# A change to a kernel

A Trainium2 kernel in raw Bass. Each change is traced through the code before it is run; then its result is given, and at the end why.

## The inputs

The reference program's inputs, by name, type and shape:

~~~text
x: float32 [16, 256, 128]
ctx_512: float32 [16, 64, 64]
L0_attn_qkv_w: float32 [128, 384]
L0_attn_qkv_b: float32 [384]
L0_attn_out_w: float32 [128, 128]
L0_attn_out_b: float32 [128]
L0_xattn_Wk: float32 [128, 128]
L0_xattn_bk: float32 [128]
L0_xattn_Wq: float32 [128, 128]
L0_xattn_bq: float32 [128]
L0_xattn_Wv: float32 [128, 128]
L0_xattn_bv: float32 [128]
L0_xattn_Wck: float32 [64, 128]
L0_xattn_bck: float32 [128]
L0_xattn_Wcq: float32 [128, 128]
L0_xattn_bcq: float32 [128]
L0_xattn_Wcv: float32 [64, 128]
L0_xattn_bcv: float32 [128]
L0_xattn_Wp: float32 [128, 128]
L0_xattn_bp: float32 [128]
L0_ffn_gate_w: float32 [128, 4]
L0_ffn_gate_b: float32 [4]
L0_ffn_dp_w1: float32 [128, 64]
L0_ffn_dp_b1: float32 [64]
L0_ffn_dp_w2: float32 [64, 1]
L0_ffn_dp_b2: float32 [1]
L0_ffn_ew1: float32 [4, 128, 256]
L0_ffn_eb1: float32 [4, 256]
L0_ffn_ew2: float32 [4, 256, 128]
L0_ffn_eb2: float32 [4, 128]
L1_attn_Wqkv: float32 [384, 128]
L1_attn_bqkv: float32 [384]
L1_attn_Wgate: float32 [128, 128]
L1_attn_bgate: float32 [128]
L1_attn_Wout: float32 [128, 128]
L1_attn_bout: float32 [128]
L1_attn_pos_bias: float32 [68, 16]
L1_attn_offsets: int32 [68]
L1_xattn_Wq: float32 [128, 128]
L1_xattn_Wkv: float32 [256, 64]
L1_xattn_Wo: float32 [128, 128]
L1_ffn_Wg: float32 [128, 8]
L1_ffn_gamma: float32 [8, 128]
L1_ffn_beta: float32 [8, 128]
L1_ffn_W1: float32 [8, 128, 512]
L1_ffn_b1: float32 [8, 512]
L1_ffn_W2: float32 [8, 512, 128]
L1_ffn_b2: float32 [8, 128]
L2_attn_Wqkv_w: float32 [384, 128]
L2_attn_Wqkv_b: float32 [384]
L2_attn_out_w: float32 [128, 128]
L2_attn_out_b: float32 [128]
L2_xattn_Wq: float32 [128, 128]
L2_xattn_bq: float32 [128]
L2_xattn_Wk: float32 [64, 128]
L2_xattn_bk: float32 [128]
L2_xattn_Wv: float32 [64, 128]
L2_xattn_bv: float32 [128]
L2_xattn_Wo: float32 [128, 128]
L2_xattn_bo: float32 [128]
L2_ffn_g1: float32 [128]
L2_ffn_w_qkv: float32 [128, 384]
L2_ffn_w_o: float32 [128, 128]
L2_ffn_g2: float32 [128]
L2_ffn_w_router: float32 [128, 8]
L2_ffn_w1: float32 [8, 128, 256]
L2_ffn_w2: float32 [8, 256, 128]
L3_attn_w_qkv: float32 [384, 128]
L3_attn_w_proj: float32 [128, 128]
L3_attn_b_proj: float32 [128]
L3_xattn_Wq: float32 [128, 1024]
L3_xattn_Wk: float32 [64, 1024]
L3_xattn_Wv: float32 [64, 1024]
L3_xattn_Wo: float32 [1024, 128]
L3_xattn_bo: float32 [128]
L3_ffn_keys: float32 [16, 128]
L3_ffn_w1: float32 [16, 512, 128]
L3_ffn_b1: float32 [16, 512]
L3_ffn_w2: float32 [16, 128, 512]
L3_ffn_b2: float32 [16, 128]
L3_ffn_rw: float32 [16, 128]
L3_ffn_rb: float32 [16]
~~~

## The kernel

This version passes the check below. Parts that the changes do not touch are left out, as marked.

~~~python
import concourse.bass as bass
from concourse import mybir
from contextlib import ExitStack
import numpy as np
F32 = mybir.dt.float32
BF16 = mybir.dt.bfloat16
I32 = mybir.dt.int32
ALU = mybir.AluOpType
ACT = mybir.ActivationFunctionType
AX = mybir.AxisListType
NCH = 8
START, STOP = 0, 12
RS8 = float(8 ** -0.5)
NEG = -1e30
class Tok:
    def __init__(self, sem=None, val=0):
        self.sem, self.val, self.used = sem, val, False
class Queues:
    def __init__(self, nc, ctx):
        self.nc, self.ctx = nc, ctx
        self.q = {k: [] for k in ("pe", "act", "dve", "pool", "sp")}
        self.nsem = 0
        self.dsems = []
        self.new_phase()
    def sem(self, name):
        self.nsem += 1
        return self.ctx.enter_context(self.nc.semaphore(f"{name}{self.nsem}"))
    def new_phase(self):
        self.sems = {k: self.sem("s_" + k) for k in ("pe", "act", "dve", "pool")}
# ... lines 30 to 32 left out
        def walk(w):
            if isinstance(w, Tok):
                w.used = True
                flat.append(w)
            elif w is not None:
                for v in w:
                    walk(v)
# ... lines 40 to 42 left out
    def count(self):
        n = {}
        for eng in ("pe", "act", "dve", "pool"):
            for fn, waits, t in self.q[eng]:
                if t is not None and t.used:
                    n[t.sem.name] = n.get(t.sem.name, 0) + 1
                    t.val = n[t.sem.name]
    def emit(self, eng, e):
        seen = {}
        for fn, waits, t in self.q[eng]:
            need = {}
            for w in waits:
                if seen.get(w.sem.name, 0) < w.val and need.get(w.sem.name, (None, 0))[1] < w.val:
                    need[w.sem.name] = (w.sem, w.val)
            for n, (s, v) in need.items():
                e.wait_ge(s, v)
                seen[n] = v
            ins = fn(e)
            if t is not None and t.used:
                ins.then_inc(t.sem, 1)
class Slot:
    def __init__(self, ap):
        self.ap, self.rel, self.held = ap, [], False
    def take(self):
        assert not self.held
        self.held = True
        return self.rel
    def free(self, *toks):
        self.held = False
        self.rel = list(toks)
class Ring:
    def __init__(self, slots):
        self.slots, self.n, self.line = slots, 0, []
    def take(self):
        s = self.slots[self.n % len(self.slots)]
        self.n += 1
        return s, list(s.take())
def free_slot(*rings):
    me = object()
    for r in rings:
        r.line.append(me)
    while any(r.line[0] is not me or r.slots[r.n % len(r.slots)].held for r in rings):
        yield
    for r in rings:
        r.line.pop(0)
class Turn:
    def __init__(self):
        self.held, self.line = False, []
    def enter(self):
        me = object()
        self.line.append(me)
        while self.held or self.line[0] is not me:
            yield
        self.line.pop(0)
        self.held = True
    def leave(self):
        self.held = False
class DSem:
    def __init__(self, Q, name):
        self.Q, self.sem, self.n = Q, Q.sem(name), 0
        Q.dsems.append(self)
    def dma(self, waits, out, in_, eng="sp"):
        self.n += 16
        sem = self.sem
        self.Q.add(eng, waits, lambda e: e.dma_start(out, in_).then_inc(sem, 16)).used = False
        t = Tok(self.sem, self.n)
        return t
def run_pipeline(gens, skew):
    at = [i * skew for i in range(len(gens))] if isinstance(skew, int) else skew
    live, nxt, t = [], 0, 0
    while live or nxt < len(gens):
        while nxt < len(gens) and t >= at[nxt]:
            live.append(gens[nxt])
            nxt += 1
# ... lines 117 to 122 left out
def program(nc, A, out, stop=12):
    ctx = ExitStack()
    with ctx:
        Q = Queues(nc, ctx)
        def sb(name, shape, dt=F32):
            return ctx.enter_context(nc.sbuf_tensor(name, shape, dt))
        def mm(w, o, l, r, s=True, t=True):
            return Q.add("pe", w, lambda e: e.matmul(o, l, r, start=s, stop=t))
        def tr(w, o, i, idn):
            return Q.add("pe", w, lambda e: e.transpose(o, i, idn))
        def act(w, o, i, f=ACT.Copy, scale=1.0, bias=0.0):
            return Q.add("act", w, lambda e: e.activation(o, i, f, bias=bias, scale=scale))
        def tt(w, o, a, b, op, eng="dve"):
            return Q.add(eng, w, lambda e: e.tensor_tensor(o, a, b, op))
        def ts(w, o, a, s1, s2, op0, op1=None, eng="dve"):
            if op1 is None:
                return Q.add(eng, w, lambda e: e.tensor_scalar(o, a, s1, None, op0))
            return Q.add(eng, w, lambda e: e.tensor_scalar(o, a, s1, s2, op0, op1))
        def stt(w, o, a, s, b, op0, op1):
            return Q.add("dve", w, lambda e: e.scalar_tensor_tensor(out=o, in0=a, scalar=s, in1=b, op0=op0, op1=op1))
        def red(w, o, i, op):
            return Q.add("dve", w, lambda e: e.tensor_reduce(o, i, axis=AX.X, op=op))
        def cp(w, o, i, eng="dve"):
            return Q.add(eng, w, lambda e: e.tensor_copy(o, i))
        def ms(w, o, v, eng="pool"):
            return Q.add(eng, w, lambda e: e.memset(o, v))
        def rcp(w, o, i):
            return Q.add("dve", w, lambda e: e.reciprocal(o, i))
        X = sb("X", [128, 32, 128])
        XT = sb("XT", [128, 4096])
# ... lines 153 to 155 left out
        PS = ctx.enter_context(nc.psum_tensor("ps", [128, 8, 512], F32))
        bank = [Slot(PS[:, i, :]) for i in range(8)]
        class Banks:
            def __init__(self, groups):
                self.groups, self.n = groups, 0
            def take(self):
                g = self.groups[self.n % len(self.groups)]
                self.n += 1
                w = [list(bank[i].take()) for i in g]
                ap = PS[:, g[0]:g[0] + len(g), :]
                class H:
                    pass
                h = H()
                h.ap = ap if len(g) > 1 else PS[:, g[0], :]
                def free(*toks):
                    for i in g:
                        bank[i].free(*toks)
                h.free = free
                return h, w
        MX = Banks([[0], [1]])
        ST = Banks([[2, 3], [4, 5]])
        PV = Banks([[6]])
        PJ = Banks([[7]])
        UP = Banks([[0], [1], [2], [3]])
        DN = Banks([[4], [5]])
        s_const = DSem(Q, "d_const")
        WB = sb("WB", [128, 4352])
# ... lines 183 to 200 left out
        KS = [sb(f"KS{i}", [128, 16, 512], BF16) for i in range(2)]
        QS = [sb(f"QS{i}", [128, 8, 512], BF16) for i in range(2)]
        VA = [sb(f"VA{i}", [128, 64, 9]) for i in range(2)]
# ... lines 204 to 216 left out
        EXPS = Turn()
        QX = Slot(sb("QX", [128, 8, 512], BF16))
# ... lines 219 to 229 left out
        def ring(name, n, shape, dt=F32):
            return Ring([Slot(sb(f"{name}{i}", shape, dt)) for i in range(n)])
        FF = ring("FF", 2, [128, 512])
        GG = ring("GG", 1, [128, 512])
        HH = ring("HH", 3, [128, 3, 512], BF16)
        M3 = ring("M3", 2, [128, 16, 4])
        MB = ring("MB", 2, [128, 2, 32], BF16)
        MT = ring("MT", 2, [32, 256], BF16)
        TV = ring("TV", 1, [128, 512])
        bank[6].rel = [ms(None, PS[:, 6, :], 0.0, eng="dve")]
        PT = ring("PT", 4, [128, 1024])
        RC = ring("RC", 2, [128, 32])
        OO = ring("OO", 2, [128, 2, 128])
        OC = ring("OC", 1, [128, 2, 128])
        OT = ring("OT", 2, [128, 512])
        RR = ring("RR", 2, [128, 4, 128])
        BS = ring("BS", 2, [128, 4, 6])
        MV = ring("MV", 2, [128, 4, 2])
        RSD = ring("RSD", 2, [128, 4])
        BIG = sb("BIG", [128, 10520])
        QSLOT = (0, 0, 0, 1, 1, 2)
        KSLOT = (0, 1, 2, 0, 1, 0)
        def split3(src, ts_, w):
            hh, wh = HH.take()
            t1 = act([ts_, wh], hh.ap[:, 0, 0:w], src[:, 0:w])
            t2 = tt([ts_, t1], src[:, 0:w], src[:, 0:w], hh.ap[:, 0, 0:w], ALU.subtract, eng="pool")
            t3 = act(t2, hh.ap[:, 1, 0:w], src[:, 0:w])
            t4 = tt([t2, t3], hh.ap[:, 2, 0:w], src[:, 0:w], hh.ap[:, 1, 0:w], ALU.subtract, eng="pool")
            return hh, [t1, t3, t4], t4
        def stack_q(hh, ht, slot, wslot):
            t = None
            for par in range(2):
                for s in range(6):
                    t = slot.ds.dma([ht, wslot], slot.ap[48 * par + 8 * s:48 * par + 8 * s + 8, :, :],
                                    hh.ap[64 * par:64 * par + 64, QSLOT[s], :])
            return t
        def stack_k(hh, ht, slot, wslot):
            t = None
            for par in range(2):
                for s in range(6):
                    t = slot.ds.dma([ht, wslot], slot.ap[48 * par + 8 * s:48 * par + 8 * s + 8, 8 * par:8 * par + 8, :],
                                    hh.ap[64 * par:64 * par + 64, KSLOT[s], :])
            return t
# ... lines 273 to 295 left out
        def neg_max(m, tm, mb, wm, order):
            for qt in range(2):
                if order == "self":
                    v = m.ap[:, :, qt:qt + 1].rearrange("p (a b) o -> p a (b o)", a=2)
                else:
                    v = m.ap[:, :, qt:qt + 1].rearrange("p (b a) o -> p a (b o)", a=2)
                o = mb.ap[:, qt, :].rearrange("p (a s b) -> p a s b", a=2, s=2)
                t1 = ts([tm, wm], o[:, :, 0, :], v, -1.0, None, ALU.mult)
                t2 = stt([t1], o[:, :, 1, :], v, -1.0, o[:, :, 0, :], ALU.mult, ALU.subtract)
            m.free(t2)
            return t2
        def max_rows(mb, t2):
            pj, wp = PJ.take()
            pb = pj.ap.bitcast(BF16)
            for qt in range(2):
                t3 = tr([t2, wp, t_idb], pb[0:32, 128 * qt:128 * qt + 128], mb.ap[:, qt, :], idb[:, :])
            mb.free(t3)
            mt, wt = MT.take()
            t4 = cp([t3, wt], mt.ap[:, :], pb[0:32, 0:256])
            pj.free(t4)
            return mt, t4
        def shift_rows(mb, t2, qslot, bb):
            mt, t4 = max_rows(mb, t2)
            t5 = qslot.dm[bb].dma([t4], qslot.ap[96:100, :, 256 * bb:256 * bb + 256], mt.ap[:, :])
            mt.free(t5)
            return t5
# ... lines 322 to 340 left out
        def max_pass(qs, qd, ks, kd, mode, bias, bb, res):
# ... lines 342 to 344 left out
            for hh in range(16):
# ... lines 346 to 353 left out
                for qt, o, n in parts:
# ... lines 355 to 357 left out
                    elif mode == "causal":
                        t1 = mm([t_c, t_idb], mx.ap[:, o + n - 128:o + n], idb[:, :], mskQ[:, :], s=False)
                    elif mode == "add" and qt == 0:
                        t1 = mm([bias[4], t_idb], mx.ap[:, o:o + 256], idb[:, :], bias[0][:, 0:256], s=False)
                    elif mode == "add":
# ... lines 363 to 444 left out
        def four(s4, pv, wv, ts_, ps_, va, vt, bb, causal):
# ... lines 446 to 448 left out
            for kt in range(2):
                for j in range(4):
                    hh = 4 * s4 + j
                    lo = 128 if kt == 1 and causal else 0
                    o = 256 if kt == 1 else 0
                    t5 = mm([ts_, wv, vt], pv.ap[32 * j:32 * j + 9, 256 * g + lo:256 * g + 256],
# ... lines 455 to 457 left out
        def to_ot(oo, to, ot, wot, bb):
            pj, wp = PJ.take()
            for qt in range(2):
                t1 = tr([to, wp, t_c], pj.ap[:, 128 * qt:128 * qt + 128], oo.ap[:, qt, :], idf[:, :])
            oo.free(t1)
            t2 = act([t1, wot], ot.ap[:, 256 * bb:256 * bb + 256], pj.ap[:, 0:256])
            pj.free(t2)
            return t2
        EPS = 1e-5
        NW = ring("NW", 2, [128, 3, 4])
# ... lines 468 to 497 left out
        def transpose_x(c, src, t4):
            pj, wp = PJ.take()
            for i in range(4):
                t5 = tr([t4, wp, t_c], pj.ap[:, 128 * i:128 * i + 128], src[:, i, :], idf[:, :])
            t6 = act([t5, xtfree[c]], XT[:, 512 * c:512 * c + 512], pj.ap)
            pj.free(t6)
            xttok[c] = t6
            xtfree[c] = []
            return t5
# ... lines 507 to 554 left out
        def stack_q_half(hh, ht, slot, wslot, bb):
            for par in range(2):
                for s in range(6):
                    t = slot.dq[bb].dma([ht, wslot], slot.ap[48 * par + 8 * s:48 * par + 8 * s + 8, :, 256 * bb:256 * bb + 256],
                                        hh.ap[64 * par:64 * par + 64, QSLOT[s], 0:256])
            return t
        def self_attention(c, bb, S, Wd, mode, rope=None, bias=None, reps=1, gate=None, cross=None, xn=None, keep=None):
            S = S.setdefault(c, {})
# ... lines 563 to 626 left out
        def attend(skew, w, mode, **kw):
            S = {}
            units = [(c, bb) for c in range(NCH) for bb in range(2)]
            if isinstance(skew, int):
                skew = [u * skew + (12 if u % 2 else 0) for u in range(16)]
            order = sorted(range(16), key=lambda u: skew[u])
            gens = [(self_attention(*units[u], S, w, mode, **kw), skew[u]) for u in order]
            if "cross" in kw:
                gens = [g for i, u in enumerate(order) for g in ((kw["cross"](*units[u], S), skew[u]), gens[i])]
            run_pipeline([g for g, _ in gens], [t for _, t in gens])
        def ends(*engs):
            return [Q.q[k][-1][2] for k in (engs or ("pe", "act", "dve", "pool"))]
# ... lines 639 to 641 left out
        def load_weights(names):
            Q_ = {}
# ... lines 644 to 665 left out
        def weights_done(wd):
            WL.done[wd["half"]] = ends()
        SELF = [("q0", "wq"), ("q1", "wqs"), ("k0", "wk"), ("k1", "wks"), ("v", "wv"), ("o", "wo"),
                ("qb0", "bq"), ("qb1", "bqs"), ("kb0", "bk"), ("kb1", "bks"), ("vb", "bv"), ("ob", "bo")]
        def self_weights(pre, extra=()):
            names = [(k, f"{pre}_{n}") for k, n in SELF if f"{pre}_{n}" in A] + list(extra)
            w = load_weights(names)
            w["q"] = (w["q0"], w.get("q1"))
            w["k"] = (w["k0"], w.get("k1"))
            w["qb"] = (w["qb0"], w.get("qb1")) if "qb0" in w else None
            w["kb"] = (w["kb0"], w.get("kb1")) if "kb0" in w else None
            w.setdefault("vb", None)
            w.setdefault("ob", None)
            return w
        def rope_tables(name, after):
            ds = DSem(Q, "d_rope")
            C, S = BIG[:, 0:512], BIG[:, 512:1024]
            ds.dma(after, C, A[name + "_c"])
            t = ds.dma(after, S, A[name + "_s"])
            return (C, S, t)
        CT = sb("CT", [64, 2048])
        ct_t = DSem(Q, "d_ct").dma(None, CT[:, :], A["ctxT"])
        KC = BIG[:, 0:8192].bitcast(BF16).rearrange("p (a b q k) -> p a b q k", a=8, b=16, q=2)
        VB = BIG[:, 8192:8192 + 2304].rearrange("p (b a k) -> p b a k", b=16, a=8)
# ... lines 690 to 810 left out
            qs.free(tpv)
            yield from out_proj(c, ot, tot, Wd["o"], Wd["t"], Wd["ob"], [rd], xn=xn)
        ATT_SKEW = 11
        GAP3 = 8
        REP4 = 110
        CRS_SKEW = 14
        def rms_input(g, tg):
            def f(c, t4, own=False):
                rr, wr = RR.take()
                t5 = rms_scale(c, t4, rr, wr, own)
                yield
                pj, wp = PJ.take()
                for i in range(4):
                    t6 = tr([t5, wp], pj.ap[:, 128 * i:128 * i + 128], rr.ap[:, i, :], idf[:, :])
                rr.free(t6)
                t7 = act([t6, xtfree[c], tg], XT[:, 512 * c:512 * c + 512], pj.ap, ACT.Copy, scale=g)
                pj.free(t7)
                xttok[c] = t7
                xtfree[c] = []
            return f
        def rms_scale(c, t4, rr, wr, own=False):
            rs, wrs = RSD.take()
            bs, wb = BS.take()
            x = own if own else X[:, 4 * c:4 * c + 4, :]
            k = tt([t4, wr], rr.ap[:, :, :], x, x, ALU.mult, eng="pool")
            k = red([k, wb], bs.ap[:, :, 0], rr.ap[:, :, :], ALU.add)
            k = ts(k, bs.ap[:, :, 1], bs.ap[:, :, 0], 1.0 / 128, None, ALU.mult)
            k = rsqrt([k, wrs], rs.ap[:, 0:4], bs.ap[:, :, 1], 1e-6)
            bs.free(k)
            for i in range(4):
                k = ts(k, rr.ap[:, i, :], x[:, i, :], rs.ap[:, i:i + 1], None, ALU.mult)
            rs.free(k)
            return k
        def sub(n):
            on = START <= n < STOP
            if on:
                Q.new_phase()
            return on
        if sub(0):
            w = self_weights("L0a")
            rope = rope_tables("rope0", None)
            attend(ATT_SKEW, w, "none", rope=rope)
            weights_done(w)
            BigMem.free = ends("dve")
        if sub(1):
            w = self_weights("L0x", [("cq", "L0x_wcq"), ("ck", "L0x_wck"), ("cv", "L0x_wcv"),
                                     ("cqb", "L0x_bcq"), ("ckb", "L0x_bck"), ("cvb", "L0x_bcv")])
            kct, vbt = cross_setup(w["ck"], w["ckb"], w["cv"], w["cvb"], w["t"])
            QXr = Ring([QX])
            def cross_unit(c, bb, S):
                S = S.setdefault(c, {})
                if bb == 0:
                    yield from free_slot(QXr)
                    qx, wq = QXr.take()
                    ff, tf = project(XT[:, 512 * c:512 * c + 512], xttok[c], (w["cq"],), w["t"], (w["cqb"],), None)
                    S["xrd"] = Q.q["pe"][-1][2]
                    yield
                    hq, hqt, fr = split3(ff.ap, tf, 512)
                    ff.free(fr)
                    S["xqd"] = stack_q(hq, hqt, qx, wq)
                    hq.free(S["xqd"])
                    for _ in range(4):
                        yield
                    S["xgo"] = True
                while "xgo" not in S:
                    yield
                oc, tc, tpv = yield from cross_scores(QX, S["xqd"], kct, vbt, 2 * c + bb, bb)
                S["oc", bb] = (oc, tc)
                if bb == 1:
                    QX.free(tpv)
            attend(13, w, "causal", cross=cross_unit)
            weights_done(w)
            BigMem.free = ends("pe")
        WE = [BIG[:, 1032 * i:1032 * i + 1028] for i in range(3)]
        HB = [Slot(BIG[:, 3096 + 2048 * i:3096 + 2048 * i + 2048].rearrange("p (a b) -> p a b", a=4)) for i in range(3)]
        GW = BIG[:, 9240:9752].rearrange("p (t e) -> p t e", e=16)
        GS = [Slot(BIG[:, 9752 + 384 * i:9752 + 384 * i + 384].rearrange("p (a t e) -> p a t e", a=6, t=4))
              for i in range(2)]
        def bc(ap, shape, pat, **kw):
            return ap.rearrange(pat, **kw).to_broadcast(shape)
        def ranks(k, o, v, E, tri):
            a, wa = PT.take()
            b, wb = PT.take()
            sh = [128, 4, E, E]
            va = a.ap[:, 0:4 * E * E].rearrange("p (t x y) -> p t x y", t=4, x=E)
            vb = b.ap[:, 0:4 * E * E].rearrange("p (t x y) -> p t x y", t=4, x=E)
            oth = bc(v, sh, "p t (o e) -> p t o e", o=1)
            own = bc(v, sh, "p t (e o) -> p t e o", o=1)
            k1 = tt([k, wa], va, oth, own, ALU.is_gt)
            k2 = tt([k, wb], vb, oth, own, ALU.is_equal)
            for t in range(4):
                k3 = tt(k2, vb[:, t], vb[:, t], tri.rearrange("p (x y) -> p x y", x=16)[:, 0:E, 0:E], ALU.mult, eng="pool")
            k4 = tt([k1, k3], va, va, vb, ALU.add, eng="pool")
            k5 = red(k4, o, va, ALU.add)
            a.free(k5)
            b.free(k4)
            return k5
        def gate_unit(c, E, w, gw, gb, kind, res):
            xt, xtt = XT[:, 512 * c:512 * c + 512], xttok[c]
            gs, wg = GS[c % 2], list(GS[c % 2].take())
            lg, rk, ex, sm, mx = (gs.ap[:, i, :, 0:E] for i in range(5))
            pj, wp = PJ.take()
            for i in range(4):
                o = pj.ap[:, 16 * i:16 * i + E]
                k = mm([wp, xtt, w["t"], gw[1]], o, xt[:, 128 * i:128 * i + 128], gw[0], t=gb is None)
                if gb is not None:
                    k = mm([gw[1]], o, ones1[:, :], gb, s=False)
            rd = k
            k = cp([k, wg], lg, pj.ap[:, 0:64].rearrange("p (t e) -> p t e", t=4)[:, :, 0:E])
            pj.free(k)
            kt = None
            if kind == "L0":
                pj, wp = PJ.take()
                k1 = mm(wp, pj.ap[0:64, :], w["dw1"], xt)
                ff, wf = FF.take()
                k1 = act([k1, wf], ff.ap[0:64, :], pj.ap[0:64, :], ACT.Relu, bias=w["db1"])
                pj.free(k1)
                yield
                pj, wp = PJ.take()
                for i in range(4):
                    mm([wp, k1], pj.ap[:, i:i + 1], ff.ap[0:64, 128 * i:128 * i + 128], w["dw2"], t=False)
                    k1 = mm(None, pj.ap[:, i:i + 1], ones1[:, :], w["db2"], s=False)
                ff.free(k1)
                z, a, e = (gs.ap[:, 5, i, 0:4] for i in range(3))
                k1 = cp(k1, z, pj.ap[:, 0:4])
                pj.free(k1)
                k1 = act(k1, a, z, ACT.Abs)
                k1 = act(k1, a, a, ACT.Exp, scale=-1.0)
                k1 = ts(k1, a, a, 1.0, None, ALU.add)
                k1 = act(k1, a, a, ACT.Ln)
                k1 = stt(k1, z, z, 0.0, a, ALU.max, ALU.add)
                k1 = ts(k1, z, z, -0.5, 1.0 / 1.5, ALU.add, ALU.mult)
                k1 = ts(k1, z, z, 0.0, 1.0, ALU.max, ALU.min)
                k1 = ts(k1, z, z, 3.0, 1.0, ALU.mult, ALU.add)
                ka = ts(k1, a, z, 1.5, 1.0, ALU.is_ge, ALU.add)
                ka = stt(ka, e, z, 2.5, a, ALU.is_gt, ALU.add)
                kt = stt(ka, a, z, 3.5, e, ALU.is_ge, ALU.add)
            yield
            if kind != "L2":
                kr = ranks(k, rk, lg, E, w["tri"])
                if kind == "L0":
                    kr = tt([kr, kt], rk, rk, bc(a, [128, 4, E], "p (t o) -> p t o", o=1), ALU.is_lt)
                else:
                    kr = ts(kr, rk, rk, 1.5 if kind == "L1" else 3.5, None, ALU.is_lt)
            yield
            k1 = red(k, sm[:, :, 0:1], lg, ALU.max)
            k1 = tt(k1, ex, lg, bc(sm[:, :, 0:1], [128, 4, E], "p t o -> p t o"), ALU.subtract)
            k1 = act(k1, ex, ex, ACT.Exp)
            if kind != "L2":
                k1 = tt([k1, kr], ex, ex, rk, ALU.mult)
            k1 = red(k1, sm[:, :, 0:1], ex, ALU.add)
            k1 = rcp(k1, sm[:, :, 1:2], sm[:, :, 0:1])
            g = GW[:, 4 * c:4 * c + 4, 0:E]
            k1 = tt([k1, BigMem.free], g, ex, bc(sm[:, :, 1:2], [128, 4, E], "p t o -> p t o"), ALU.mult)
            yield
            if kind == "L2":
                kr = ranks(k1, rk, g, E, w["tri"])
                k1 = stt(kr, g, rk, 1.5, g, ALU.is_lt, ALU.mult)
                gs.free(k1)
                res[c] = k1
                return
            res[c] = k1
            if kind == "L1":
                k2 = red(k1, sm[:, :, 2:3], g, ALU.add)
                for i in range(4):
                    x = X[:, 4 * c + i, :]
                    xtok[c] = stt([k2, xtok[c]], x, x, sm[:, i, 2:3], x, ALU.mult, ALU.add)
            gs.free(k1, xtok[c])
            pj, wp = PJ.take()
            for i in range(4):
                k2 = tr([k1, wp], pj.ap[0:E, 128 * i:128 * i + 128], g[:, i, :], idf[:, :])
            ff, wf = FF.take()
            k2 = cp([k2, wf], ff.ap[0:E, :], pj.ap[0:E, :])
            pj.free(k2)
            yield
            pj, wp = PJ.take()
            for i in range(4):
                k3 = mm([k2, wp], pj.ap[:, 128 * i:128 * i + 128], ff.ap[0:E, 128 * i:128 * i + 128], w["b2"])
            ff.free(k3)
            x = X[:, 4 * c:4 * c + 4, :]
            xtok[c] = tt([k3, xtok[c]], x, x, pj.ap.rearrange("p (a b) -> p a b", a=4), ALU.add)
            pj.free(xtok[c])
            yield
        def experts(E, F, w1, w2, b1, func, gates, kind=None, w=None, xn=None, done=None):
            nh = F // 128
            ds = [DSem(Q, "d_we") for _ in range(3)]
            wtok = {}
            last = {}
            slotfree = [BigMem.free] * 3
            def load(e):
                i = e % 3
                ds[i].dma(slotfree[i], WE[i][:, 0:F], A[w1][e])
                if b1:
                    ds[i].dma(slotfree[i], WE[i][:, 1024:1024 + nh], A[b1][e])
                wtok[e] = ds[i].dma(slotfree[i], WE[i][:, 512:512 + nh * 128], A[w2][e])
            load(0)
            load(1)
            for h in HB:
                h.rel = BigMem.free or []
            def unit(e, c):
                if c == 0 and e + 2 < E:
                    load(e + 2)
                we = WE[e % 3]
                xin, xtt = XT[:, 512 * c:512 * c + 512], xttok[c]
                nx = None
                if kind == "L1":
                    nx, wn = FF.take()
                    xtt = ts([xtt, wn, w["t"]], nx.ap[:, :], xin, w["ga"][:, e:e + 1], w["be"][:, e:e + 1], ALU.mult, ALU.add,
                             eng="pool")
                    xin = nx.ap[:, :]
                hb = HB[(e * NCH + c) % 3]
                wh = list(hb.take())
                for hc in range(nh):
                    up, wu = UP.take()
                    k1 = mm([wu, xtt, wtok[e]], up.ap, we[:, 128 * hc:128 * hc + 128], xin)
                    if func is ACT.Relu and hc % 2:
                        if b1:
                            k2 = ts([k1, wh], hb.ap[:, hc, :], up.ap, we[:, 1024 + hc:1025 + hc], 0.0, ALU.add, ALU.max)
                        else:
                            k2 = ts([k1, wh], hb.ap[:, hc, :], up.ap, 0.0, None, ALU.max)
                    elif b1:
                        k2 = act([k1, wh], hb.ap[:, hc, :], up.ap, func, bias=we[:, 1024 + hc:1025 + hc])
                    else:
                        k2 = act([k1, wh], hb.ap[:, hc, :], up.ap, func)
                    up.free(k2)
                    if hc == nh - 2:
                        k0 = k2
                if nx is not None:
                    nx.free(k1)
                yield
                dn, wd = DN.take()
                for i in range(4):
                    for hc in range(nh):
                        k3 = mm([wd, k2, k0], dn.ap[:, 128 * i:128 * i + 128], hb.ap[:, hc, 128 * i:128 * i + 128],
                                we[:, 512 + 128 * hc:640 + 128 * hc], s=hc == 0, t=hc == nh - 1)
                hb.free(k3)
                for i in range(4):
                    x = X[:, 4 * c + i, :]
                    xtok[c] = stt([k3, xtok[c], gates[c]], x, dn.ap[:, 128 * i:128 * i + 128],
                                  GW[:, 4 * c + i, e:e + 1], x, ALU.mult, ALU.add)
                dn.free(xtok[c])
                if c == NCH - 1:
                    slotfree[e % 3] = k3
                if e == E - 1:
                    yield
                    x = X[:, 4 * c:4 * c + 4, :]
                    t4 = layer_norm(c, x, xtok[c])
                    yield
                    xtfree[c] = [k1]
                    if done is None:
                        transpose_x(c, x, t4)
                    yield
            run_pipeline([unit(e, c) for e in range(E) for c in range(NCH)], 1)
            BigMem.free = ends("pe", "dve")
        def gates_of(E, w, gw, gb, kind):
            res = {}
            for s_ in GS:
                s_.rel = BigMem.free or []
            run_pipeline([gate_unit(c, E, w, gw, gb, kind, res) for c in range(NCH)], 3)
            return res
        if sub(2):
            w = load_weights([("gw", "L0f_gw"), ("gb", "L0f_gb"), ("tri", "c_tri"), ("dw1", "L0f_dw1"), ("db1", "L0f_db1"),
                              ("dw2", "L0f_dw2"), ("db2", "L0f_db2"), ("b2", "L0f_b2")])
            g = gates_of(4, w, (w["gw"], None), w["gb"], "L0")
            experts(4, 256, "L0f_w1", "L0f_w2", "L0f_b1", ACT.Relu, g)
            weights_done(w)
        if sub(3):
            w = self_weights("L1a", [("g", "L1a_wg"), ("gb", "L1a_bg"), ("pb", "L1a_pb"), ("off", "L1a_offc"),
                                     ("it", "c_iota"), ("itc", "c_iotac"),
                                     ("anti", "c_anti")])
            KB = BIG[:, 0:4096].rearrange("p (h k) -> p h k", h=16)
            TMP = BIG[:, 4096:8192].rearrange("p (h k) -> p h k", h=16)
            QB = BIG[:, 8192:10240].bitcast(BF16).rearrange("p (h k) -> p h k", h=16)
            ds = DSem(Q, "d_tab")
            sc, wsc = PT.take()
            sd, wsd = PT.take()
            se, wse = PT.take()
            OH, OHT = sc.ap[0:68, 0:512], sc.ap[:, 512:648].rearrange("p (n o) -> p n o", n=2)
            OFR = sc.ap[:, 648:716]
            PMS = sd.ap[:, 0:32].rearrange("p (n h) -> p n h", n=2)
            CN = sd.ap[:, 32:34]
            OFRI = sd.ap[:, 100:168].bitcast(I32)
            OFCI = w["off"]
            OFC = sd.ap[0:68, 170:171]
            EO = sd.ap[0:68, 180:196]
            PM2 = se.ap[0:16, 0:512]
            EX2 = se.ap[0:16, 512:1024]
            TB = [BIG[0:16, 0:640], BIG[0:16, 640:1280]]
            td = ds.dma([wsd], OFRI, A["L1a_offr"].partition_broadcast(128))
            k = cp([td, wsc], OFR, OFRI)
            k = cp([w["t"], wsd], OFC, OFCI.bitcast(I32))
            k1 = ts([k], OH, w["it"], OFC, None, ALU.is_equal)
            for n in range(2):
                k2 = ts(None, OHT[:, n, :], OFR, w["itc"][:, n:n + 1], None, ALU.is_equal)
            pj, wp = PJ.take()
            pbt = w["pb"]
            onec = w["itc"][0:68, 2:3]
            for n in range(2):
                mm([wp, k1], pj.ap[:, 32 * n:32 * n + 16], OH[:, 128 * n:128 * n + 128], pbt)
                k3 = mm(None, pj.ap[:, 32 * n + 16:32 * n + 17], OH[:, 128 * n:128 * n + 128], onec)
            pv = pj.ap[:, 0:64].rearrange("p (n h) -> p n h", n=2)
            k4 = ts([k3], CN, pv[:, :, 16], 1.0, None, ALU.max)
            k4 = rcp(k4, CN, CN)
            for n in range(2):
                k5 = ts(k4, PMS[:, n, :], pv[:, n, 0:16], CN[:, n:n + 1], None, ALU.mult)
            pj.free(k5)
            pj, wp = PJ.take()
            for n in range(2):
                k6 = mm([wp, k5, k2], pj.ap[0:68, 0:16], OHT[:, n, :], PMS[:, n, :], s=n == 0, t=n == 1)
            k7 = tt(k6, EO, pbt, pj.ap[0:68, 0:16], ALU.subtract)
            pj.free(k7)
            k7 = act(k7, EO, EO, ACT.Exp)
            pj, wp = PJ.take()
            onem = w["itc"][0:68, 2:18]
            k8 = mm([wp], pj.ap[0:16, :], onem, OH)
            ms_ = FF.take()
            cnt = ms_[0].ap[0:16, :]
            k9 = cp([k8, ms_[1]], cnt, pj.ap[0:16, :])
            pj.free(k9)
            k10 = ts([k9, wse], PM2, cnt, 1.0, None, ALU.max)
            k10 = rcp(k10, PM2, PM2)
            pj, wp = PJ.take()
            k11 = mm([wp], pj.ap[0:16, :], pbt, OH)
            k12 = tt([k10, k11], PM2, PM2, pj.ap[0:16, :], ALU.mult)
            pj.free(k12)
            pj, wp = PJ.take()
            k13 = mm([wp, k7], pj.ap[0:16, :], EO, OH)
            k14 = ts([k13, wse], EX2, pj.ap[0:16, :], 1e-30, None, ALU.max)
            pj.free(k14)
            k14 = act(k14, EX2, EX2, ACT.Ln)
            k15 = tt([k14, k12], PM2, PM2, EX2, ALU.add)
            k15 = ts(k15, PM2, PM2, float(8 ** 0.5), None, ALU.mult)
            k16 = ts([k9], cnt, cnt, 0.0, NEG, ALU.is_equal, ALU.mult)
            k17 = None
            for n in range(2):
                k17 = ms(BigMem.free, TB[n], NEG, eng="dve")
            k18 = tt([k17, k16, k15], TB[0][:, 256:512], PM2[:, 0:256], cnt[:, 0:256], ALU.add)
            k19 = tt([k17, k16, k15], TB[1][:, 1:257], PM2[:, 256:512], cnt[:, 256:512], ALU.add)
            ms_[0].free(k19)
            sc.free(k13)
            sd.free(k13)
            se.free(k19)
            tab = A["scratch"]
            td = ds.dma([k18, k19], tab.rearrange("(n h) k -> h n k", n=2),
                        BIG[0:16, 0:1280].rearrange("p (n k) -> p n k", n=2))
            tb = tab.tensor
            td3 = ds.dma([td], TMP, bass.AP(tb, 129, [[1, 128], [640, 16], [1, 256]]))
            def turn(kd, dst):
                for i in range(8):
                    pj, wp = PJ.take()
                    k1 = mm([kd, wp], pj.ap, w["anti"], TMP[:, 2 * i:2 * i + 2, :])
                    k2 = act([k1, BigMem.free], dst[:, 2 * i:2 * i + 2, :], pj.ap.rearrange("p (h k) -> p h k", h=2))
                    pj.free(k2)
                return k1, k2
            k1, td2 = turn(td3, KB)
            td3 = ds.dma([k1], TMP, bass.AP(tb, 16 * 640 + 1, [[1, 128], [640, 16], [1, 256]]))
            k1, kq = turn(td3, QB)
            def gate1(c, bb, oo, to):
                xt = XT[:, 512 * c + 256 * bb:512 * c + 256 * bb + 256]
                pj, wp = PJ.take()
                for i in range(2):
                    k1 = mm([wp], pj.ap[:, 128 * i:128 * i + 128], xt[:, 128 * i:128 * i + 128], w["g"])
                oc, wo = OC.take()
                o2 = oc.ap[:, :, :].rearrange("p a b -> p (a b)")
                k2 = tt([k1, wo], oc.ap[:, :, :], pj.ap[:, 0:256].rearrange("p (a b) -> p a b", a=2),
                        w["gb"].rearrange("p (o k) -> p o k", o=1).to_broadcast([128, 2, 128]), ALU.add)
                pj.free(k2)
                k2 = act(k2, o2, o2, ACT.Exp, scale=-1.0)
                k3 = ts(k2, o2, o2, 1.0, None, ALU.add)
                k3 = rcp(k3, o2, o2)
                k4 = tt([k3, to], oo.ap[:, :, :], oo.ap[:, :, :], oc.ap[:, :, :], ALU.mult, eng="pool")
                oc.free(k4)
                yield
                return k4, k1
            bias = (QB, KB, kq, td2)
            attend(ATT_SKEW, w, "bias", bias=bias, gate=gate1)
            weights_done(w)
            BigMem.free = ends("pe")
        if sub(4):
            w = self_weights("L1x", [("ck", "L1x_wck"), ("cv", "L1x_wcv")])
            kct, vbt = cross_setup(w["ck"], None, w["cv"], None, w["t"])
            run_pipeline([cross_attention(c, w, kct, vbt) for c in range(NCH)], CRS_SKEW)
            weights_done(w)
            BigMem.free = ends("pe")
        if sub(5):
            w = load_weights([("gw", "L1f_gw"), ("tri", "c_tri"), ("b2", "L1f_b2"), ("ga", "L1f_ga"), ("be", "L1f_be")])
            g = gates_of(8, w, (w["gw"], None), None, "L1")
            def xhat(c):
                rr, wr = RR.take()
                bs, wb = BS.take()
                mv, wv = MV.take()
                rs, wrs = RSD.take()
                k = xtok[c]
                pj, wp = PJ.take()
                for i in range(4):
                    k = tr([xttok[c], wp], pj.ap[:, 128 * i:128 * i + 128], XT[:, 512 * c + 128 * i:512 * c + 128 * i + 128],
                           idf[:, :])
                kx = act([k, wr], rr.ap.rearrange("p a b -> p (a b)"), pj.ap)
                pj.free(kx)
                for i in range(4):
                    k1 = Q.add("dve", [kx, wb], lambda e, i=i: e.bn_stats(bs.ap[:, i, :], rr.ap[:, i, :]))
                for i in range(4):
                    k2 = Q.add("dve", [k1, wv], lambda e, i=i: e.bn_aggr(mv.ap[:, i, :], bs.ap[:, i, :]))
                bs.free(k2)
                yield
                k3 = rsqrt([k2, wrs], rs.ap[:, 0:4], mv.ap[:, :, 1], 1e-6)
                for i in range(4):
                    k4 = ts([k3], rr.ap[:, i, :], rr.ap[:, i, :], mv.ap[:, i, 0:1], rs.ap[:, i:i + 1],
                            ALU.subtract, ALU.mult)
                mv.free(k4)
                rs.free(k4)
                yield
                xtfree[c] = [k]
                t5 = transpose_x(c, rr.ap, k4)
                rr.free(t5)
            run_pipeline([xhat(c) for c in range(NCH)], 1)
            experts(8, 512, "L1f_w1", "L1f_w2", "L1f_b1", ACT.Relu, g, kind="L1", w=w)
            weights_done(w)
        if sub(6):
            w = self_weights("L2a")
            MM = BIG[:, 0:512].bitcast(BF16)
            dm = DSem(Q, "d_mask").dma(BigMem.free, BIG[:, 0:512], A["c_addm"])
            bias = (MM[:, 0:256], MM[:, 256:384], MM[:, 384:512], None, dm, MM[:, 512:768], MM[:, 768:1024])
            attend([8 * (u % 4) + (12 if u % 2 else 0) + REP4 * (u // 4) for u in range(16)], w, "add", bias=bias, reps=3)
            weights_done(w)
            BigMem.free = ends("pe")
        pre8 = None
        g8 = None
        if START <= 8 < STOP:
            g8 = sb("g8", [128, 2])
            tg8 = DSem(Q, "d_g").dma(None, g8[:, :], A["L2f_g"])
# ... lines 1242 to 1250 left out
                def first(c):
                    yield from pre8(c, xtok[c])
# ... lines 1253 to 1268 left out
            def b8(v):
                return bc(v, ex8, "p (e o) -> p e o", o=1)
            def total(k):
                pj, wp = PJ.take()
                k = mm([k, wp, w["t"]], pj.ap[:, 0:8], w["one"], cn)
                return pj, k
# ... lines 1275 to 1539 left out
        def _(e):
            Q.emit("pe", e)
        @block.scalar
        def _(e):
            Q.emit("act", e)
        @block.vector
        def _(e):
            Q.emit("dve", e)
        @block.gpsimd
        def _(e):
            Q.emit("pool", e)
        @block.sync
        def _(e):
            Q.emit("sp", e)
def _bf(a):
    h = (np.ascontiguousarray(a, np.float32).view(np.uint32) >> 16).astype(np.uint16)
    return h.view(np.uint32).view(np.float32)
# ... lines 1557 to 1600 left out
    def heads(pre, wq, wk, wv, wo, bq=None, bk=None, bv=None, bo=None, rope=False):
        a[pre + "_wq"], a[pre + "_wk"], a[pre + "_wv"], a[pre + "_wo"] = wq[:, perm], wk[:, perm], wv, wo[perm]
        if rope:
            a[pre + "_wqs"], a[pre + "_wks"] = wq[:, swap], wk[:, swap]
        if bq is not None:
            a[pre + "_bq"], a[pre + "_bk"], a[pre + "_bv"] = bq[perm][:, None], bk[perm][:, None], bv[None]
            if rope:
                a[pre + "_bqs"], a[pre + "_bks"] = bq[swap][:, None], bk[swap][:, None]
        if bo is not None:
            a[pre + "_bo"] = bo[None]
# ... lines 1611 to 1659 left out
def kernel(**inputs):
# ... lines 1661 to 1665 left out
    aps = {n: nc.dram_tensor("in_" + n, a.shape, mybir.dt.from_np(a.dtype), kind="ExternalInput").ap()
           for n, a in arrays.items()}
    aps["scratch"] = nc.dram_tensor("scratch", (32, 640), F32).ap()
    out = nc.dram_tensor("out_0", (16, 256, 128), F32, kind="ExternalOutput").ap()
# ... lines 1670 to 1673 left out
~~~

## The check

Each version is built for the chip and then run in the instruction-level simulator with its race detector on. The run must end, and the outputs must be finite and agree with the reference within bounds. A version can fail by a data race, a semaphore race, a deadlock, NaN or inf, wrong values, a read of memory that it has not written, or a refusal by the build. The simulator fills memory that was never written with NaN and refuses most reads of bytes that still belong to an earlier tile.

## Change 1, to the kernel above

~~~diff
--- before.py
+++ after.py
@@ -1038,6 +1038,7 @@
                 if nx is not None:
                     nx.free(k1)
                 yield
+                yield
                 dn, wd = DN.take()
                 for i in range(4):
                     for hc in range(nh):
~~~

### Trace

1. The diff has one hunk. It adds a second `yield` in `unit(e, c)` inside `experts`, between the up-projection stage (`UP` banks 0 to 3, `hb.take()`, `FF`) and the down-projection stage (`DN` banks 4 and 5, `hb.free(k3)`, the `xtok[c]` update, `slotfree[e % 3] = k3`). Every later stage of a unit moves one tick. No shape, size or engine changes, and no instruction is added.

2. Timing. `run_pipeline(..., 1)` gives `at[i] = i`, so unit n = 8e + c enters at tick n. The stepping lines of `run_pipeline` are partly left out; the trace takes one resume per tick for each live generator. Before, a unit ran its up stage at tick n and its down stage at n+1. After, the down stage is at n+2, and the layer norm of the last expert is at n+3.

3. Can `assert not self.held` on `HB` fire? The slot is `HB[(e * NCH + c) % 3]`. Unit 0 holds slot 0 from tick 0 to tick 2, unit 1 holds slot 1 from 1 to 3, unit 2 holds slot 2 from 2 to 4. Unit 3 takes slot 0 at tick 3, when unit 0 has already freed it with its k3. A middle case is unit 17: slot 2, freed at 19, taken again by unit 20 at tick 20. The last, unit 31, takes slot 1 at 31 after unit 28 freed it at 30. Three slots are enough, and `wh` still carries the earlier k3.

4. Do the PSUM banks suffer? `up` is taken and released by `up.free(k2)` within one stage, and `dn` is taken and released by `dn.free(xtok[c])` within one stage. Each take returns the last reader's token, so the order of reuse stays guarded. `nx` is likewise taken and freed before the first yield.

5. Does the residual order change? `xtok[c]` for unit (e, c) is set at 8e+c+2, and unit (e+1, c) uses it at 8e+c+10. For the last expert `xtok[c]` is set one stage before `layer_norm`. `k0` and `k2` are locals that survive the yield. This closes.

6. Is the weight slot still protected? `if c == 0 and e + 2 < E: load(e + 2)` runs in the up stage of unit (e, 0), at tick 8e. It refills slot (e+2) % 3, which is the slot of expert e-1. Its only guard is `slotfree[i]`, read at that moment. That entry is set by unit (e-1, 7), number 8e-1, in its down stage under `if c == NCH - 1`. Before, that was tick 8e, the same tick as the load; older units stepping first supplies the token. After, it is tick 8e+1, later than the load for either stepping order.

7. Real numbers in `sub(2)`, E = 4. Before the pipeline, `load(0)` goes to WE[0] and `load(1)` to WE[1]. Tick 0: `load(2)` to WE[2]. Tick 8: unit (1, 0) calls `load(3)`, i = 0. Unit 7 sets `slotfree[0]` only at tick 9, so `slotfree[0]` still equals the initial `BigMem.free`, the PE end of `sub(1)`. The three DMAs of `load(3)` therefore have no wait on any expert 0 matmul.

8. What does the sp queue do? All four loads carry the same wait, so after it passes the twelve DMAs go out in sequence. `load(0)` and `load(3)` write the same columns, `WE[0][:, 0:256]`, then 1024:1026, then 512:768. Does the common queue order them? The Trainium skill's DMA page says two DMAs through the same engine are not ordered and that a completion semaphore is needed; none is waited on here. The writes overlap without order.

9. Do the reads collide too? Expert 0's matmuls read `we[:, 128 * hc:...]` and `we[:, 512 + 128 * hc:...]` from WE[0] for units 0 to 7. They wait for `wtok[0]` = 48 on that slot's semaphore, which bounds only the first load from below. `load(3)` may write before or during those reads.

10. The semaphore is hit as well: `load(3)` raises the same `ds[0]` from 48 to 96, unordered with the PE wait for 48, so increments of either load can meet it. In `sub(5)`, E = 8, the fault repeats: `load(6)` at tick 32 sees the token of expert 0 while expert 3 uses WE[0].

11. Ranking. The missing order on WE[0] is structural, present on every schedule. The second DMA write over the first needs no PE progress, so it is met before the PE wait of step 10 and before any wrong result could be compared. The forecast is a data race in SBUF on the expert weights, with the semaphore race as the nearest alternative.

Verdict before the run: it fails with a data race (chance of passing: 3 in 100).

### Result

The version failed with a data race.

~~~text
RaceCondition: Single-core race (core 0)
WRITE(BIG) without proper synchronization with prior op WRITE(BIG) that updates d_we43 to 16, but this WRITE only waited on d_we43 >= 0. Both are SDMA packets (numbered per (queue, engine) ring, over the whole run, in the order their producers registered them): prior is packets on HWDGE queue of SP (qSPDynamicHW) engines 0,1,2,3,4,5,6,7,8,9,10,11,12,13,14,15 (#601 on engine 0); current is packets on HWDGE queue of SP (qSPDynamicHW) engines 0,1,2,3,4,5,6,7,8,9,10,11,12,13,14,15 (#610 on engine 0): same ring (engine 0), but no packet from #601 up to (not including) #610 carries DMB or WB, and a  [cut]
Prior Instruction I-61447 :  SP DMACopy wait:S[s_pe32]>=726 out=[dt.float32@BIG_set:[[10520, 128], [1, 256]]] in=[dt.float32@in_L0f_w1_set:[[256, 128], [1, 256]]] queue=qSPDynamicHW mode=Copy oob_is_err=True cce_op=AluOpType.bypass single_packet=False ant_dge_precooked=True  update:S[d_we43]+=16
Current Instruction I-61456 :  SP DMACopy out=[dt.float32@BIG_set:[[10520, 128], [1, 256]]] in=[dt.float32@in_L0f_w1_set+98304:[[256, 128], [1, 256]]] queue=qSPDynamicHW mode=Copy oob_is_err=True cce_op=AluOpType.bypass single_packet=False ant_dge_precooked=True  update:S[d_we43]+=16
~~~

## Trying a fix

Steps 6 to 8 found this. The printed packets #601 and #610 on d_we43 are load(0) and load(3), both writing WE[0] in BIG. A repair must read slotfree after expert e-1's last down stage. Calling the load from unit (e, 2), tick 8e+2, follows tick 8e+1 in either stepping order.

~~~diff
--- before.py
+++ after.py
@@ -1009,5 +1009,5 @@
                 h.rel = BigMem.free or []
             def unit(e, c):
-                if c == 0 and e + 2 < E:
+                if c == 2 and e + 2 < E:
                     load(e + 2)
                 we = WE[e % 3]
~~~

With E = 4, load(3) is queued at tick 10, after tick 9 has set slotfree[0] to unit 7's last k3. That matmul follows every weight read, and its k0 and k2 waits cover the bias reads. The increments of d_we then come after the PE wait for 48. wtok[3] is still set before unit 24 needs it. HB still fits its three slots. A left-out caller is the small remaining risk. Chance of passing: 94 in 100.

The patched version passed the check.

The run confirms that the check passes once the load is called at tick 8e+2. It shows neither that the delay of two ticks is needed nor, as the patched version was not run on a chip, what a chip does. The patch cures the fault and keeps the added `yield`. While the program is built, `load(e + 2)` is now called 14 ticks before unit (e+2, 0), not 16. No other printed place needs mending.

## Why change 1 failed

The rule that decides is in the DMA page of the Trainium skill: two DMAs on one engine's queue may finish their writes out of order, and it takes a wait on completion to order those writes. In the original kernel unit 7's down stage stored its k3 at tick 8 before unit 8's load read `slotfree[0]`, taking older generators to step first. A chip could give wrong values: expert 3's weights may overwrite those still being read for expert 0 (not run).

The trace in hindsight. Step 6 decided it by comparing tick 8e with 8e+1, and step 7 gave the instance. Recounted: semaphore values 48 and 96, units 17 to 20 and 28 to 31 on `HB`, and `load(6)` at tick 32 before unit 31's token at 33 all hold.

Steps 2, 3 and 5 to 7 rest on one resume per tick, in lines of `run_pipeline` left out; the late token in step 6 holds for either stepping order.

The result confirms step 8's missing order between DMAs. It does not show the reads of step 9 or the semaphore race of step 10. The patched version lacks both, since `load(3)` then waits for k3, which follows the PE wait for 48.

To carry over. When a stage of a software pipeline is delayed, check every token that a later unit reads from shared state while the program is being built: a list entry such as `slotfree` must be stored before the load that reads it, or the load takes a stale token.
